# A change to a kernel

A Trainium2 kernel in raw Bass. Each change is traced through the code before it is run; then its result is given, and at the end why.

## The inputs

From the reference program:

~~~python
kernel_name = 'mk_gnn_ffn_d2_gnn_r16_ad7b88'
~~~

The reference program's inputs, by name, type and shape:

~~~text
x: float32 [6250, 256]
src: int32 [100000]
dst: int32 [100000]
edge_weight: float32 [100000]
L0_gnn_W: float32 [256, 256]
L0_gnn_bias: float32 [256]
L0_gnn_gamma: float32 [256]
L0_gnn_beta: float32 [256]
L0_ffn_attention_mask: float32 [8, 1, 1, 256]
L0_ffn_wr: float32 [256, 1]
L0_ffn_br: float32 [1]
L0_ffn_w1: float32 [256, 1024]
L0_ffn_b1: float32 [1024]
L0_ffn_w2: float32 [1024, 256]
L0_ffn_b2: float32 [256]
L1_gnn_W1: float32 [256, 256]
L1_gnn_b1: float32 [256]
L1_gnn_W2: float32 [256, 256]
L1_gnn_b2: float32 [256]
L1_gnn_eps: float32 [1]
L1_gnn_offset: float32 [256]
L1_gnn_scale: float32 [256]
L1_ffn_Wr: float32 [256, 8]
L1_ffn_br: float32 [8]
L1_ffn_ln_g: float32 [8, 256]
L1_ffn_ln_b: float32 [8, 256]
L1_ffn_W1: float32 [8, 256, 1024]
L1_ffn_b1: float32 [8, 1024]
L1_ffn_W2: float32 [8, 1024, 256]
L1_ffn_b2: float32 [8, 256]
~~~

## The kernel

This version passes the check below. Parts that the changes do not touch are left out, as marked.

~~~python
from contextlib import ExitStack, contextmanager
import concourse.bass as bass
from concourse import mybir
ALU = mybir.AluOpType
ACT = mybir.ActivationFunctionType
AX = mybir.AxisListType
F32 = mybir.dt.float32
I32 = mybir.dt.int32
U32 = mybir.dt.uint32
F32R = mybir.dt.float32r
BF16 = mybir.dt.bfloat16
P = 128
# ... lines 13 to 17 left out
E = 100000
EP = 125
EJ = E // EP
GC = 20
NG = EJ // GC
EG = 5
BLK = 6 * GC
NBLK = -(-EJ // BLK)
RUN = 8
TP, TB = 50, 25
RUNS_D = -(-(GC * EP + NT * (RUN - 1)) // (RUN * P))
SLOT_C = RUNS_D * RUN
BIG = 8192
CHUNKS = (E + NT * (P - 1 + RUN - 1)) // P
TRASH = P * CHUNKS
RECORDS = TRASH + RUNS_D * P * RUN
# ... lines 34 to 40 left out
NE = 8
# ... lines 42 to 49 left out
assert EP * EJ == E and NG * GC == EJ and RUNS_D * RUN * P < BIG and CHUNKS % GB == 0 and NT % GROUP == 0 and GROUPS % 2 == 1
assert RUN == 8 and P == 128 and RUNS_D <= 4 and NG <= P and NG % EG == 0 and NT <= TP == 2 * TB and NBLK <= 7 and BLK <= P
class Steps:
    def __init__(self, engine, sem):
        self.engine, self.sem, self.base, self.n = engine, sem, 0, 0
# ... lines 55 to 66 left out
def wait(engine, sem, value):
    if not (isinstance(value, int) and value <= 0):
        engine.wait_ge(sem, value)
def build(nc, x, src, dst, edge_weight, g0_w, g0_bias, g0_gamma, g0_beta, f0_wr, f0_br, f0_w1, f0_b1, f0_w2, f0_b2,
          g1_w1, g1_b1, g1_w2, g1_b2, g1_eps, g1_offset, g1_scale, m_wr, m_br, m_g, m_b, m_w1, m_b1, m_w2, m_b2, out):
    dram = lambda name, shape, dt=F32: nc.dram_tensor(name, shape, dt, kind="Internal").ap()
# ... lines 73 to 79 stand in the diff
    expert_row = dram("expert_row", (P,), I32)
    by_node = lambda a: a[0:(NT - 1) * P, :].rearrange("(t p) d -> p t d", p=P)
    ctx = ExitStack()
    with ctx:
        def sem(name):
            return ctx.enter_context(nc.semaphore(name))
        def sb(name, shape, dt=F32, at=None):
            return (at or ctx).enter_context(nc.sbuf_tensor(name, shape, dt))
        s = Steps(nc.vector, sem("vector_step"))
        dma_open = sem("indirect_dma_open")
        psum = ctx.enter_context(nc.psum_tensor("psum", [P, 8, BANK], F32))
        X = sb("X", [P, NT + 1, D])
        ident = sb("ident", [P, P])
        columns = sb("columns", [P, P])
        before = sb("before", [P, P])
# ... lines 95 to 97 left out
        chunk_tile = sb("chunk_tile", [1, 7 * P], I32)
# ... lines 99 to 102 left out
        expert = sb("expert", [1, P], I32)
        tile_pairs = sb("tile_pairs", [P, 1], I32)
        slot = sb("slot", [P, 2 * NT], I32)
        share = sb("share", [P, NT, 2])
        node_of = sb("node_of", [P, SC], I32)
# ... lines 108 to 113 left out
        def row(of, t):
            return of[:, bass.ds(t, 1), :].rearrange("p a d -> p (a d)")
        def group_rows(of, g):
            return of[:, bass.ts(g, GROUP), :]
# ... lines 118 to 153 left out
        with ExitStack() as scope, nc.Block() as block:
            here = lambda name, shape, dt=F32: sb(name, shape, dt, scope)
            src_i = here("src_i", [P, EJ], I32)
            dst_i = here("dst_i", [P, EJ], I32)
            w_e = here("w_e", [P, EJ])
            tile_b = here("tile_b", [P, EJ], BF16)
            code = here("code", [P, EJ])
            tile_i = code[:].bitcast(I32)
            hot = here("hot", [P, TP, EJ], BF16)
            in_group = here("in_group", [P, EJ])
# ... lines 164 to 168 left out
            col_total = here("col_total", [P, NBLK, TP])
            total = here("total", [P, TP])
            padded_i = here("padded_i", [P, NT], I32)
            padded, upto_run, first_run = here("padded", [P, NT]), here("upto_run", [P, NT]), here("first_run", [P, NT])
            run_slot = here("run_slot", [P, TP])
            base_hi, base_lo = (of[:].bitcast(BF16)[:, 0:EJ] for of in (src_i, dst_i))
            nchunk_i = here("nchunk_i", [P, NT], I32)
# ... lines 176 to 179 left out
            chunk_no = here("chunk_no", [P, 7])
            chunk_tile_f = here("chunk_tile_f", [P, 7])
            chunk_tile_i = here("chunk_tile_i", [P, 7], I32)
            run_no = here("run_no", [P, RUNS_D])
            over = here("over", [P, EJ])
# ... lines 185 to 195 stand in the diff
            small_i = here("small_i", [P, 2 * P + NBLK * NG], I32)
            zero = to_row[:].rearrange("p u j q -> p (u j q)")
            words = 2 * RECORDS // P
            by_row = records.rearrange("(r f) -> r f", f=2)
            src_in, rest_in = sem("src_in"), sem("dst_and_weight_in")
# ... lines 201 to 205 left out
            consts_done, hot_done = sem("consts_done"), sem("hot_done")
            counts_made, counts_kept = sem("counts_made"), sem("counts_kept")
            COLUMN_TOTALS, SAME_GROUP, GROUP_TOTALS, SUMS_OVER_GROUPS, BASES = 1, 2, 3, 5, 6
            COLUMNS_KEPT, GROUPS_KEPT, RUNS_KNOWN = 1, 2, 3
            hi_kept, lo_kept, bases_moved = sem("base_hi_kept"), sem("base_lo_kept"), sem("bases_moved")
# ... lines 211 to 218 stand in the diff
            STATS_PER, XN_FROM, XN_PER = 7, 9, 2
            def columns_of(b):
                return min(BLK, EJ - b * BLK)
            def base_bank(b):
                return psum[0:TP, 4 + b // 4, b % 4 * BLK:b % 4 * BLK + columns_of(b)]
# ... lines 224 to 230 stand in the diff
            @block.sync
            def _(sp):
                sp.dma_start(src_i[0:EP, :], src.rearrange("(p j) -> p j", j=EJ)).then_inc(src_in, 16)
                sp.dma_start(dst_i[0:EP, :], dst.rearrange("(p j) -> p j", j=EJ)).then_inc(rest_in, 16)
                sp.dma_start(w_e[0:EP, :], edge_weight.rearrange("(p j) -> p j", j=EJ)).then_inc(rest_in, 16)
                sp.wait_ge(zero_set, 1)
                sp.dma_start(records.rearrange("(q c) -> q c", q=P), zero[:, 0:words]).then_inc(records_clear, 16)
                left = slots_out[2 * MIN_PAIRS * MT:MTILES * MT, :].rearrange("(h q r) d -> h q (r d)", h=2, q=P)
                for h in range(2):
                    sp.dma_start(left[h], zero[:, 0:(MTILES - 2 * MIN_PAIRS) * MT // (2 * P) * D]).then_inc(slots_clear, 16)
                sp.wait_ge(pads_set, 1)
# ... lines 242 to 252 stand in the diff
                sp.wait_ge(map_moved, 16)
                sp.dma_start(chunk_tile[:], chunk_tile_row.rearrange("(a k) -> a k", a=1)).then_inc(map_moved, 16)
                for t in range(NT):
                    sp.wait_ge(xn_ready, t + 1)
# ... lines 257 to 264 left out
            def _(pool):
                pool.memset(zero, 0.0).then_inc(zero_set, 1)
                pool.iota(small_i[:, 0:P], [[1, P]], base=0, channel_multiplier=0).then_inc(iota_done, 1)
                pool.iota(small_i[:, P:P + 1], [[0, 1]], base=0, channel_multiplier=1).then_inc(iota_done, 1)
                pool.iota(small_i[:, P + 8:P + 15], [[P, 7]], base=0, channel_multiplier=1).then_inc(iota_done, 1)
# ... lines 270 to 285 stand in the diff
                    pool.wait_ge(rec_kept, g + 1)
                    if g >= 1:
                        pool.wait_ge(scattered[(g - 1) % 2], 16 * RUNS_D * ((g - 1) // 2 + 1))
                    pool.sem_inc(dma_open, 1)
                    for d in range(RUNS_D):
# ... lines 291 to 300 stand in the diff
                dve.memset(X[:, NT - 1:NT + 1, :], 0.0).then_inc(pads_set, 1)
                dve.wait_ge(iota_done, 6)
                s(dve.tensor_copy(columns[:], small_i[:, 0:P]))
                s(dve.tensor_copy(part[:], small_i[:, P:P + 1]))
                s(dve.memset(ones_b[:], 1.0))
                s(dve.memset(hot[0:EP, NT:TP, :], 0.0))
                s(dve.tensor_copy(chunk_no[:], small_i[:, P + 8:P + 15]))
                s(dve.tensor_copy(run_no[:], small_i[:, P + 16:P + 16 + RUNS_D]))
                s(dve.tensor_scalar(ident[:], columns[:], part[:, 0:1], None, ALU.is_equal))
                s(dve.tensor_scalar(before[:], columns[:], part[:, 0:1], None, ALU.is_gt))
# ... lines 311 to 314 left out
                s(dve.tensor_scalar(over[:, 0:NBLK * NG], group_v, float(1 - GC), None, ALU.is_ge))
# ... lines 316 to 318 left out
                s(dve.tensor_scalar(over[0:NG, :], in_group[0:NG, :], float(1 - GC), None, ALU.is_ge))
# ... lines 320 to 322 left out
                s(dve.scalar_tensor_tensor(ranker_f[:], ident[:], float(BIG), before[:], ALU.mult, ALU.add))
                s(dve.tensor_scalar(off_edges[:], part[:], float(EP), None, ALU.is_ge))
# ... lines 325 to 330 left out
                s(dve.tensor_scalar(tile_i[0:EP, :], src_i[0:EP, :], 7, None, ALU.logical_shift_right))
                s(dve.tensor_copy(tile_b[0:EP, :], tile_i[0:EP, :]))
                for t in range(NT):
                    dve.tensor_scalar(hot[0:EP, t, :], tile_b[0:EP, :], float(t), None, ALU.is_equal).then_inc(hot_done, 1)
                dve.wait_ge(counts_made, SAME_GROUP)
                s(dve.tensor_tensor(earlier[0:BLK, :], psum[0:BLK, 1, 0:BLK], before[0:BLK, 0:BLK], ALU.mult))
                dve.wait_ge(rest_in, 32)
                s(dve.tensor_scalar(src_i[0:EP, :], src_i[0:EP, :], P - 1, None, ALU.bitwise_and))
                s(dve.scalar_tensor_tensor(code[0:EP, :], dst_i[0:EP, :], float(P), src_i[0:EP, :], ALU.mult, ALU.add))
                dve.wait_ge(counts_made, COLUMN_TOTALS)
                whole = EJ // BLK
# ... lines 342 to 346 left out
                dve.tensor_copy(total[0:NG, :], psum[0:NG, 2, 0:TP]).then_inc(counts_kept, 1)
                dve.wait_ge(counts_kept, GROUPS_KEPT)
                s(dve.tensor_scalar(padded_i[0:NG, :], total[0:NG, 0:NT], float(RUN - 1), None, ALU.add))
                s(dve.tensor_scalar(padded_i[0:NG, :], padded_i[0:NG, :], 3, None, ALU.logical_shift_right))
# ... lines 351 to 353 left out
                dve.tensor_scalar(run_slot[0:NG, 0:NT], first_run[0:NG, :], float(RUN), None, ALU.mult).then_inc(counts_kept, 1)
                dve.wait_ge(counts_kept, RUNS_KNOWN)
                dve.wait_ge(counts_made, SUMS_OVER_GROUPS)
                s(dve.tensor_scalar(nchunk_i[:], psum[:, 3, 0:NT], float(P - 1 + RUN - 1), None, ALU.add))
                s(dve.tensor_scalar(nchunk_i[:], nchunk_i[:], 7, None, ALU.logical_shift_right))
# ... lines 359 to 363 left out
                for bank, n in ((4, 4 * BLK), (5, EJ - 4 * BLK)):
                    at = slice((bank - 4) * 4 * BLK, (bank - 4) * 4 * BLK + n)
                    dve.tensor_tensor(base_lo[0:TP, at], psum[0:TP, bank, 0:n], base_hi[0:TP, at], ALU.subtract).then_inc(lo_kept, 1)
# ... lines 367 to 371 left out
                def spread_edges(k):
                    n = chunk_groups(k)
                    dve.tensor_tensor(spread[0:NG, 0:n, :], edges[0:NG, :].unsqueeze(1).to_broadcast([NG, n, 2 * (NT + 1)]),
                                      ident[0:NG, EG * k:EG * k + n].unsqueeze(2).to_broadcast([NG, n, 2 * (NT + 1)]),
                                      ALU.mult).then_inc(spread_ready, 1)
                def place_runs(k):
                    n = chunk_groups(k)
                    dve.wait_ge(edges_spread, k + 1)
                    of = psum[:, 7, 0:n * 2 * (NT + 1)].rearrange("p (g e) -> p g e", g=n)
                    four = [P, n, RUNS_D, NT + 1]
                    reached = over[:, 0:n * RUNS_D * (NT + 1)].rearrange("p (g d t) -> p g d t", g=n, d=RUNS_D)
                    s(dve.tensor_tensor(reached, of[:, :, 0:NT + 1].unsqueeze(2).to_broadcast(four),
                                        run_no[:].unsqueeze(1).unsqueeze(3).to_broadcast(four), ALU.is_le))
                    s(dve.tensor_tensor(reached, reached, of[:, :, NT + 1:2 * (NT + 1)].unsqueeze(2).to_broadcast(four), ALU.mult))
                    s(dve.tensor_reduce(moved[:, 0:n, :], reached, AX.X, ALU.add))
                    dve.scalar_tensor_tensor(place[:, EG * k:EG * k + n, :], run_no[:].unsqueeze(1).to_broadcast([P, n, RUNS_D]), float(RUN),
                                             moved[:, 0:n, :], ALU.mult, ALU.add).then_inc(placed, 1)
                spread_edges(0)
                s(dve.tensor_tensor(passed, chunk_no[:].unsqueeze(2).to_broadcast([P, 7, NT]),
                                    upto[:].unsqueeze(1).to_broadcast([P, 7, NT]), ALU.is_ge))
                s(dve.tensor_reduce(chunk_tile_f[:], passed, AX.X, ALU.add))
                dve.tensor_scalar(chunk_tile_i[:], chunk_tile_f[:], float(NT - 1), None, ALU.min).then_inc(map_ready, 1)
                place_runs(0)
# ... lines 395 to 419 stand in the diff
                        spread_edges(g // EG + 1)
                    if g % EG == 2 and g // EG + 1 < NG // EG:
                        place_runs(g // EG + 1)
                    if g < NT // STATS_PER:
# ... lines 424 to 433 left out
            @block.scalar
            def _(act):
                act.wait_ge(counts_made, BASES)
                act.copy(base_hi[0:TP, 0:4 * BLK], psum[0:TP, 4, 0:4 * BLK]).then_inc(hi_kept, 1)
# ... lines 438 to 447 stand in the diff
                        act.wait_ge(scale_ready, 1)
                    for t in tiles_in(g):
                        if t >= 4:
                            act.wait_ge(stored[t % 4], 16 * (t // 4))
# ... lines 452 to 454 left out
            def _(pe):
                for t in range(NT):
                    pe.wait_ge(hot_done, t + 1)
                    for b in range(NBLK):
                        ins = pe.matmul(psum[0:columns_of(b), 0, b * 64 + t:b * 64 + t + 1], hot[0:EP, t, b * BLK:b * BLK + columns_of(b)],
                                        ones_b[0:EP, :], start=True, stop=True)
# ... lines 461 to 464 left out
                for b in range(NBLK):
                    n = columns_of(b)
                    ins = pe.matmul(psum[0:NG, 2, 0:TP], group_of[0:n, b, :], col_total[0:n, b, :], start=b == 0, stop=b == NBLK - 1)
                ins.then_inc(counts_made, 1)
                pe.wait_ge(counts_kept, GROUPS_KEPT)
                pe.matmul(psum[0:NG, 2, 64:64 + TP], before[0:NG, 0:NG], total[0:NG, :], start=True, stop=True).then_inc(counts_made, 1)
                pe.matmul(psum[:, 3, 0:TP], ones[0:NG, :], total[0:NG, :], start=True, stop=True).then_inc(counts_made, 1)
# ... lines 472 to 484 left out
                def rank(g):
                    if g >= 2:
                        pe.wait_ge(slots_read, g - 1)
                    for b in range(2):
                        ins = pe.matmul(psum[:, 2 * (g % 2) + b, 0:GC * TB].rearrange("p (j t) -> p t j", t=TB), ranker[0:EP + 2, :],
# ... lines 490 to 512 stand in the diff
        complete = sb("complete", [1, STEPS], at=graph)
        finished = sb("finished", [1, STEPS + 1], at=graph)
        finish_tile = sb("finish_tile", [1, STEPS + 2], I32, at=graph)
        def edge_fields(scope, name):
            return (sb(name + "source", [P, CHUNKS], I32, at=scope), sb(name + "local", [P, CHUNKS], at=scope), sb(name + "weight", [P, CHUNKS], at=scope))
        field_scope = ctx.enter_context(ExitStack())
        source, local, weight = edge_fields(field_scope, "e0_")
        with ExitStack() as scope, nc.Block() as block:
            here = lambda name, shape, dt=F32: sb(name, shape, dt, scope)
            rows = here("rows", [P, 7, 2 * P])
            code_i, local_i = here("code_i", [P, 4 * P], I32), here("local_i", [P, 4 * P], I32)
            rows_in = [sem("rows_in0"), sem("rows_in1")]
            turned, ends_made, weights_made, fields_out = (sem(w) for w in ("fields_turned", "ends_made", "weights_made", "fields_out"))
# ... lines 526 to 529 left out
            def _(sp):
# ... lines 531 to 535 left out
                for of, to in zip((source, local, weight), kept_fields):
                    sp.dma_start(to, of[:]).then_inc(fields_out, 16)
                sp.wait_ge(fields_out, 48)
            @block.tensor
            def _(pe):
                for b in range(7):
                    if b % 4 == 0:
                        pe.wait_ge(rows_in[b // 4], 64 if b == 0 else 48)
                    for f in range(2):
                        ins = pe.transpose(psum[:, 2 * f + b // 4, b % 4 * P:b % 4 * P + rows_of(b)],
                                           rows[0:rows_of(b), b, :].rearrange("p (q f) -> p f q", f=2)[:, f, :],
                                           ident[0:rows_of(b), 0:rows_of(b)])
                    if b in (3, 6):
                        ins.then_inc(turned, 1)
            @block.vector
            def _(dve):
                for h, (lo, hi) in enumerate(HALVES):
                    dve.wait_ge(turned, h + 1)
# ... lines 554 to 557 left out
                    dve.tensor_scalar(source[:, lo:hi], code_i[:, 0:n], 7, None, ALU.logical_shift_right).then_inc(ends_made, 1)
                    s(dve.tensor_scalar(local_i[:, 0:n], code_i[:, 0:n], P - 1, None, ALU.bitwise_and))
                    dve.tensor_copy(local[:, lo:hi], local_i[:, 0:n]).then_inc(ends_made, 1)
            @block.scalar
            def _(act):
                for h, (lo, hi) in enumerate(HALVES):
                    act.wait_ge(turned, h + 1)
                    act.copy(weight[:, lo:hi], psum[:, 2 + h, 0:hi - lo]).then_inc(weights_made, 1)
        class FinishedTile:
            def __init__(self, here, name):
                self.rows = here("rows", [P, D])
                self.staged, self.turned = sem(name + "staged"), sem(name + "tile_turned")
            def stage(self, act, k, t):
                wait(act, self.turned, k)
                act.copy(self.rows[:], row(A, t)).then_inc(self.staged, 1)
            def turn(self, pe, k, bank_free, times):
                wait(pe, bank_free, times)
                pe.wait_ge(self.staged, k + 1)
                for i in range(KD):
                    ins = pe.transpose(psum[:, 7, i * P:(i + 1) * P], self.rows[:, i * P:(i + 1) * P], ident[:])
                ins.then_inc(self.turned, 1)
        class NodeRows:
            def __init__(self, here):
# ... lines 581 to 584 left out
                self.xt_out, self.across, self.made, self.made_out = (sem("g0_" + w) for w in ("xt_out", "across", "made", "made_out"))
# ... lines 586 to 590 left out
            def keep_turned(self, act, k):
                act.wait_ge(self.tile.turned, k + 1)
                act.copy(self.xt[:].rearrange("p k n -> p (k n)"), psum[:, 7, 0:D]).then_inc(self.xt_out, 1)
            def first_product(self, pe, k):
# ... lines 595 to 599 left out
                ins.then_inc(self.across, 1)
# ... lines 601 to 605 left out
            def count(self, dve, k, t):
                dve.wait_ge(self.across, k + 1)
# ... lines 608 to 613 left out
            def keep_result(self, act, k, t):
                act.wait_ge(self.made, k + 1)
                act.sem_inc(dma_open, 1)
                act.copy(row(A, t), psum[:, 7, 0:D]).then_inc(self.made_out, 1)
        class GraphTiles:
# ... lines 619 to 642 left out
            def keep_turned(self, act, k):
                act.wait_ge(self.tile.turned, k + 1)
                act.copy(self.xt[:].rearrange("p k n -> p (k n)"), psum[:, 7, 0:D]).then_inc(self.xt_out, 1)
# ... lines 646 to 686 left out
            def add_offset(self, dve):
                dve.wait_ge(self.loaded, self.LOADS * 16)
                for g in range(GROUPS):
                    ins = dve.tensor_tensor(group_rows(X, g), group_rows(X, g), self.offset[:].unsqueeze(1).to_broadcast([P, GROUP, D]),
# ... lines 691 to 706 left out
        def aggregate(rows, name, through_mlp, source, local, weight):
# ... lines 708 to 710 left out
            with ExitStack() as scope, nc.Block() as block:
# ... lines 712 to 718 left out
                def sums_of(c):
                    return psum[:, c // 2 % BANKS, c % 2 * D:(c % 2 + 1) * D]
# ... lines 721 to 746 left out
                def _(dve):
                    def make_routes(n, g):
                        u = n % 2
                        for j in range(g * GSEM, (g + 1) * GSEM):
                            ins = dve.tensor_scalar(route[:, u, j, :], columns[:], local[:, n * GB + j:n * GB + j + 1],
                                                    weight[:, n * GB + j:n * GB + j + 1], ALU.is_equal, ALU.mult)
                        ins.then_inc(routed, 1)
                    def add_sums(n, g):
# ... lines 755 to 760 left out
                        for j in range(GSEM):
# ... lines 762 to 766 left out
                            dve.tensor_tensor(to, to, sums_of(c), ALU.add).then_inc(added, 1)
# ... lines 768 to 798 left out
                def _(pe):
                    pe.wait_ge(tiles_of.loaded, tiles_of.LOADS * 16 if through_mlp else 16)
                    for n in range(STEPS):
                        u = n % 2
                        for g in range(GROUPS_OF):
                            pe.wait_ge(routed, n * GROUPS_OF + g + 1)
                            pe.wait_ge(gathered[u][g], (uses + n // 2 + 1) * (16 * GSEM))
                            for j in range(g * GSEM, (g + 1) * GSEM):
# ... lines 807 to 809 left out
                                ins = pe.matmul(sums_of(c), route[:, u, j, :], got[:, u, j, :], start=True, stop=True)
# ... lines 811 to 871 left out
        class Turn:
            def __init__(self, name, scope, groups=2):
                self.ring = sb(name + "ring", [P, groups, GROUP, D], at=scope)
                self.ready, self.turned, self.out = sem(name + "ring_ready"), sem(name + "turned"), sem(name + "turned_out")
# ... lines 876 to 879 left out
            def turn(self, pe, g, u, m, again):
# ... lines 881 to 884 left out
                for k in range(KD):
                    ins = pe.transpose(psum[:, m, k * P:(k + 1) * P], self.ring[:, u, m, k * P:(k + 1) * P], ident[:])
                ins.then_inc(self.turned, 1)
        class TokenWeights:
# ... lines 889 to 902 left out
            def split_high(self, act):
                act.wait_ge(self.loaded, 64)
                act.copy(self.w1_hi[:], self.ht[:]).then_inc(self.high, 1)
                act.copy(self.w2_hi[:], self.w2[:]).then_inc(self.high, 1)
                act.copy(self.b2_hi[:], self.b2[:]).then_inc(self.high, 1)
                act.copy(self.ones_r[:], ones[0:1, :]).then_inc(self.high, 1)
# ... lines 909 to 917 left out
        with ExitStack() as scope, nc.Block() as block:
# ... lines 919 to 930 left out
            def _(sp):
                for to, of in ((gamma, g0_gamma), (beta, g0_beta), (bias, g0_bias)):
                    sp.dma_start(to[:], of).then_inc(params, 16)
# ... lines 934 to 938 left out
            def _(act):
# ... lines 940 to 943 left out
                def turn_out(g, u, again):
                    for m in range(GROUP):
                        act.wait_ge(turn.turned, g * GROUP + (m + 1))
                        act.copy(AT[:, :, bass.ds((g * GROUP + m) * P, P)], psum[:, m, 0:D].rearrange("p (k n) -> p k n", k=KD)
# ... lines 948 to 967 left out
            def _(dve):
# ... lines 969 to 980 left out
                for v, of in enumerate((gain, shift)):
                    for k in range(KD):
                        ins = dve.tensor_scalar(diagonal[:, v, k, :], ident[:], of[:, k:k + 1], None, ALU.mult)
                ins.then_inc(diagonal_ready, 1)
                dve.wait_ge(coef_rows, 1)
                gain_row, shift_row = (psum[:, 7, v * D:(v + 1) * D].unsqueeze(1).to_broadcast([P, GROUP, D]) for v in range(2))
# ... lines 987 to 996 left out
                def normalise(g, u, again):
                    if again:
                        dve.wait_ge(turn.turned, g * GROUP - GROUP)
# ... lines 1000 to 1002 left out
                    dve.tensor_tensor(scored[:], turn.ring[:, u, :, :], wr[:].unsqueeze(1).to_broadcast([P, GROUP, D]),
                                      ALU.mult).then_inc(score_step, 1)
                    dve.wait_ge(score_step, 2 * g + 1)
                    dve.tensor_reduce(wgt[:, bass.ts(g, GROUP)], scored[:], AX.X, ALU.add).then_inc(score_step, 1)
# ... lines 1007 to 1009 left out
        class TopK:
            STEPS = 36
            def __init__(self, scope):
                here = lambda what, shape, dt=F32: sb("topk_" + what, shape, dt, scope)
                self.valid, self.sign, self.key = here("valid", [P, NT]), here("sign", [P, NT], I32), here("key", [P, NT], I32)
                self.half_i, self.hi, self.lo = here("half_i", [P, NT], I32), here("hi", [P, NT]), here("lo", [P, NT])
# ... lines 1016 to 1029 left out
            def search(self, dve, s):
# ... lines 1031 to 1039 left out
                w_i = wgt[:].bitcast(I32)
                s(dve.tensor_scalar(sign[:], w_i, 31, -(1 << 31), ALU.arith_shift_right, ALU.bitwise_or))
                s(dve.tensor_tensor(key[:], w_i, sign[:], ALU.bitwise_xor))
                s(dve.tensor_scalar(half_i[:], key[:], 16, 0xFFFF, ALU.logical_shift_right, ALU.bitwise_and))
                s(dve.tensor_copy(hi[:], half_i[:]))
                s(dve.tensor_scalar(half_i[:], key[:], 0xFFFF, None, ALU.bitwise_and))
# ... lines 1046 to 1049 left out
                def find(keys, T, at):
                    s(dve.memset(T[:], 0.0))
                    with s.loop(0, 16, 3) as b:
# ... lines 1053 to 1055 left out
                        dve.wait_ge(counted_all, b + (at + 1))
# ... lines 1057 to 1063 left out
                s(dve.tensor_scalar(equal[:], hi[:], self.T_hi[:, 0:1], None, ALU.is_equal))
# ... lines 1065 to 1067 left out
                s(dve.tensor_scalar(equal[:], lo[:], self.T_lo[:, 0:1], None, ALU.is_equal))
# ... lines 1069 to 1081 left out
        with ExitStack() as scope, nc.Block() as block:
# ... lines 1083 to 1091 left out
            QUARTER = HB * MT // 4
# ... lines 1093 to 1095 left out
            def rounds(engine, start, work):
                def at(n, u):
# ... lines 1098 to 1102 left out
                for n in range(start, 2):
                    work(n, n >= 0, at(n, n % 2))
                with engine.Fori(1, SEARCH_UNITS // 2) as i:
                    for u in range(2):
                        work(2 * i + u, True, at(2 * i + u, u))
                for n in range(SEARCH_UNITS - 1, SEARCH_UNITS + 1):
                    work(n, n < SEARCH_UNITS, at(n, n % 2))
                with engine.Fori((SEARCH_UNITS + 1) // 2, UNITS // 2 - 1) as i:
                    for u in range(2):
                        work(2 * i + u, False, at(2 * i + u, u))
                for n in range(UNITS - 3, UNITS):
                    work(n, False, at(n, n % 2))
            @block.tensor
            def _(pe):
                def work(n, searching, part):
                    if part(1):
                        m, u = part(1)
                        pe.wait_ge(x_ready, m + 1)
                        for b in range(HB):
                            wait(pe, hid_out, m * HB + (b - 3))
                            for k in range(KD):
                                at_w = slice((k * HB + b) * P, (k * HB + b + 1) * P)
# ... lines 1125 to 1129 left out
                    if part(0):
                        m, u = part(0)
                        pe.wait_ge(h_split, (m + 1) * 4)
                        for j in range(2):
                            wait(pe, made_out, 2 * m + (j - 1))
                            for b in range(HB):
                                at_h = slice(b * MT + j * P, b * MT + (j + 1) * P)
                                at_w = slice(b * D, (b + 1) * D)
# ... lines 1138 to 1143 left out
            def _(act):
                def work(n, searching, part):
                    if part(2):
                        m, u = part(2)
                        wait(act, hid, HB * (m - 1))
                        act.copy(xt_hi[:, u, :, :], AT[:, :, bass.ts(m, MT)]).then_inc(x_hi_ready, 1)
                    if part(1):
                        m, u = part(1)
                        wait(act, made, 2 * (m - 1))
                        for q in range(4):
# ... lines 1154 to 1158 left out
                            of = slice(q * QUARTER, (q + 1) * QUARTER)
                            act.wait_ge(hid_out, m * HB + (q + 1) * (HB // 4))
                            act.copy(ht_hi[:, u, of], ht[:, of]).then_inc(h_hi, 1)
                    if part(0):
                        m, u = part(0)
                        act.wait_ge(x_ready, m + 1)
                        for j in range(2):
                            act.wait_ge(made, 2 * m + (j + 1))
                            act.copy(AT[:, :, bass.ts(2 * m + j, P)],
# ... lines 1168 to 1170 left out
            def _(pool):
                def work(n, searching, part):
# ... lines 1173 to 1177 left out
                    if part(1):
                        m, u = part(1)
                        for q in range(4):
                            of = slice(q * QUARTER, (q + 1) * QUARTER)
                            pool.wait_ge(h_hi, 4 * m + (q + 1))
                            pool.tensor_tensor(ht_lo[:, u, of], ht[:, of], ht_hi[:, u, of], ALU.subtract).then_inc(h_split, 1)
# ... lines 1184 to 1201 left out
        with ExitStack() as scope, nc.Block() as block:
            fields_in = sem("fields_in")
            eps1 = sb("eps1", [P, 1], at=scope)
# ... lines 1205 to 1209 left out
            def _(sp):
                sp.dma_start(eps1[:], g1_eps.partition_broadcast(P)).then_inc(eps_in, 16)
                for to, of in zip((source, local, weight), kept_fields):
                    sp.dma_start(to[:], of).then_inc(fields_in, 16)
# ... lines 1214 to 1237 left out
        with ExitStack() as scope, nc.Block() as block:
            here = lambda what, shape, dt=F32: sb("r_" + what, shape, dt, scope)
            C = 2 * NT
# ... lines 1241 to 1244 left out
            hot = here("hot", [P, NT, 2, NE])
# ... lines 1246 to 1252 left out
            ntile_i, ntile = here("ntile_i", [P, NE], I32), here("ntile", [P, NE])
            tiles_upto, first = here("tiles_upto", [P, NE]), here("first", [P, NE])
            at = here("at", [P, C, NE])
            slot_f = here("slot_f", [P, C])
            past, exp_f, exp_i = here("past", [P, NE]), here("exp_f", [P, 1]), here("exp_i", [P, 1], I32)
# ... lines 1258 to 1267 left out
            hot_ready, ranked = sem("r_hot"), sem("r_ranked")
# ... lines 1269 to 1288 left out
            def _(act):
# ... lines 1290 to 1292 left out
                def turn_out(g, u, again):
                    for m in range(GROUP):
                        act.wait_ge(turn.turned, g * GROUP + (m + 1))
                        if again or u:
                            act.wait_ge(scored, g * GROUP + (m + 1 - GROUP))
                        act.copy(xr[:, m, :], psum[:, m, 0:D]).then_inc(turn.out, 1)
# ... lines 1299 to 1305 left out
            def _(pe):
# ... lines 1307 to 1321 left out
                for h in range(2):
                    part_of = flat[:, h * NT * NE:(h + 1) * NT * NE]
                    pe.matmul(psum[:, 3 + h, 0:NT * NE], before[:], part_of, start=True, stop=True).then_inc(ranked, 1)
                    pe.matmul(psum[:, 5 + h, 0:NT * NE], ones[:], part_of, start=True, stop=True).then_inc(ranked, 1)
# ... lines 1326 to 1334 left out
            def _(dve):
# ... lines 1336 to 1368 left out
                dve.tensor_tensor(top[:], top[:], pick[:].unsqueeze(2).to_broadcast([P, NT, 2]), ALU.subtract).then_inc(exp_ask, 1)
                dve.wait_ge(ranked, 4)
# ... lines 1371 to 1392 left out
                def hots(g, u, again):
# ... lines 1394 to 1400 left out
                    dve.tensor_tensor(is_hi[:, u, :, :], columns[:, 0:SC].unsqueeze(1).to_broadcast([P, 2 * GROUP, SC]),
                                      slot_hi[:, bass.ts(g, 2 * GROUP)].unsqueeze(2).to_broadcast([P, 2 * GROUP, SC]),
                                      ALU.is_equal).then_inc(hots_ready, 1)
# ... lines 1404 to 1419 left out
        with ExitStack() as scope, nc.Block() as block:
# ... lines 1421 to 1438 left out
            turned, x_ready = sem("e_turned"), sem("e_x_ready")
# ... lines 1440 to 1442 left out
            QUARTER = HB * MT // 4
            def rounds(engine, start, work, loop=None):
                def at(n, u, left):
# ... lines 1446 to 1482 left out
            def _(pool):
                def work(part):
                    if part(3):
                        m, u = part(3)
                        wait(pool, turned, m - 1)
# ... lines 1488 to 1501 left out
            def _(pe):
                def work(part):
# ... lines 1504 to 1515 left out
                    if part(2):
# ... lines 1517 to 1523 left out
                        ins.then_inc(turned, 1)
# ... lines 1525 to 1538 left out
            def _(dve):
                def work(part):
                    if part(1):
                        m, u = part(1)
                        wait(dve, made, 2 * (m - 1))
                        for q in range(4):
                            of = slice(q * QUARTER, (q + 1) * QUARTER)
                            dve.wait_ge(hid_out, m * HB + (q + 1) * (HB // 4))
                            s(dve.tensor_copy(ht_hi[:, u, of], ht[:, of]))
                            dve.tensor_tensor(ht_lo[:, u, of], ht[:, of], ht_hi[:, u, of], ALU.subtract).then_inc(h_split, 1)
                    if part(2):
                        m, u = part(2)
                        one = expert_of(dve, m)
                        dve.wait_ge(turned, m + 1)
# ... lines 1553 to 1574 left out
            def _(act):
                def work(part):
                    if part(2):
# ... lines 1578 to 1580 left out
                        act.copy(w1_hi[:, u, :], w1[:]).then_inc(w1_hi_ready, 1)
# ... lines 1582 to 1595 left out
                    if part(1):
# ... lines 1597 to 1599 left out
                        act.copy(w2_hi[:, u, :], w2[:]).then_inc(w2_hi_ready, 1)
# ... lines 1601 to 1672 left out
~~~

## The check

Each version is built for the chip and then run in the instruction-level simulator with its race detector on. The run must end, and the outputs must be finite and agree with the reference within bounds. A version can fail by a data race, a semaphore race, a deadlock, NaN or inf, wrong values, a read of memory that it has not written, or a refusal by the build. The simulator fills memory that was never written with NaN and refuses most reads of bytes that still belong to an earlier tile.

## Change 1, to the kernel above

~~~diff
--- before.py
+++ after.py
@@ -73,7 +73,6 @@
     table = [dram("table0", (NT * P, D)), dram("table1", (NT * P, D))]
     records = dram("records", (2 * RECORDS,))
     kept_fields = [dram("edge_source", (P, CHUNKS), I32), dram("edge_local", (P, CHUNKS)), dram("edge_weights", (P, CHUNKS))]
-    base_rows = dram("base_rows", (2, TP * EJ), BF16)
     chunk_tile_row = dram("chunk_tile_row", (7 * P,), I32)
     expert_table = dram("expert_table", (NT * P, D))
     slots_out = dram("slots_out", (MTILES * MT, D))
@@ -185,11 +184,11 @@
             passed = over[:, 0:7 * NT].rearrange("p (k t) -> p k t", t=NT)
             moved = here("moved", [P, EG, RUNS_D])
             place = here("place", [P, NG, RUNS_D], I32)
-            slot_f = here("slot_f", [P, GC])
-            slot_i, row_i, high_i, column_i = (here(w, [P, GC], I32) for w in ("slot_i", "row_i", "high_i", "column_i"))
+            slot_i, row_i, high_i, column_i = (here(w, [P, 2, GC], I32) for w in ("slot_i", "row_i", "high_i", "column_i"))
             to_row = here("to_row", [P, 2, GC, P])
             to_column = here("to_column", [P, 2, GC, SLOT_C], BF16)
             value = here("value", [P, 2, GC, 2, SLOT_C])
+            across = here("across", [2 * SLOT_C, 2, P])
             rec = here("rec", [P, 2, RUNS_D, RUN, 2])
             xn = here("xn", [P, 4, D])
             minus_mean = here("minus_mean", [P, NT])
@@ -211,8 +210,8 @@
             map_ready, map_moved = sem("map_ready"), sem("map_moved")
             spread_ready, edges_spread, placed = sem("spread_ready"), sem("edges_spread"), sem("placed")
             ranked, slots_read = sem("ranked"), sem("slots_read")
-            to_row_ready, to_column_ready, valued = sem("to_row_ready"), sem("to_column_ready"), sem("valued")
-            permuted, rec_kept = sem("permuted"), sem("rec_kept")
+            to_row_ready = sem("to_row_ready")
+            permuted, across_kept, turned, rec_kept = (sem(w) for w in ("permuted", "across_kept", "records_turned", "rec_kept"))
             scattered = [sem("scattered0"), sem("scattered1")]
             scale_ready, xn_ready = sem("x_scale_ready"), sem("xn_ready")
             stored = [sem(f"xn_stored{u}") for u in range(4)]
@@ -224,7 +223,7 @@
             def chunk_groups(k):
                 return min(EG, NG - EG * k)
             def sums_of(u):
-                return psum[:, 5 + u, 0:2 * SLOT_C]
+                return psum[0:2 * SLOT_C, 5 + u, 0:P]
             def tiles_in(g):
                 first = max(0, g - XN_FROM) * XN_PER
                 return range(first, min(NT, first + XN_PER)) if g >= XN_FROM else range(0)
@@ -242,11 +241,9 @@
                 sp.dma_start(X[:, 0:NT - 1, :], by_node(x)).then_inc(x_loaded, 16)
                 sp.dma_start(X[0:NLAST, NT - 1, :], x[(NT - 1) * P:N, :]).then_inc(x_loaded, 16)
                 sp.wait_ge(hi_kept, 2)
-                sp.dma_start(base_rows[0].rearrange("(t j) -> t j", j=EJ), base_hi[0:TP, :]).then_inc(bases_moved, 16)
+                sp.dma_start(hot[EP:EP + 1, :, :], base_hi[0:TP, :]).then_inc(bases_moved, 16)
                 sp.wait_ge(lo_kept, 2)
-                sp.dma_start(base_rows[1].rearrange("(t j) -> t j", j=EJ), base_lo[0:TP, :]).then_inc(bases_moved, 16)
-                sp.wait_ge(bases_moved, 32)
-                sp.dma_start(hot[EP:EP + 2, :, :].rearrange("p t j -> p (t j)"), base_rows).then_inc(bases_moved, 16)
+                sp.dma_start(hot[EP + 1:EP + 2, :, :], base_lo[0:TP, :]).then_inc(bases_moved, 16)
                 sp.wait_ge(map_ready, 1)
                 sp.dma_start(chunk_tile_row.rearrange("(k p) -> p k", p=P), chunk_tile_i[:],
                              allow_slow_non_contiguous=True).then_inc(map_moved, 16)
@@ -270,16 +267,7 @@
                 pool.iota(small_i[:, P + 16:P + 16 + RUNS_D], [[P, RUNS_D]], base=0, channel_multiplier=1).then_inc(iota_done, 1)
                 pool.iota(small_i[:, 2 * P:2 * P + NBLK * NG], [[-BLK, NBLK], [GC, NG]], base=0, channel_multiplier=-1).then_inc(iota_done, 1)
                 pool.iota(tile_i, [[-1, EJ]], base=0, channel_multiplier=GC).then_inc(iota_done, 1)
-                pool.wait_ge(rest_in, 32)
                 pool.wait_ge(records_clear, 16)
-                def give_values(g):
-                    u, at = g % 2, slice(g * GC, (g + 1) * GC)
-                    pool.wait_ge(to_column_ready, g + 1)
-                    if g >= 2:
-                        pool.wait_ge(permuted, g - 1)
-                    for f, of in enumerate((code, w_e)):
-                        pool.tensor_tensor(value[0:EP, u, :, f, :], to_column[0:EP, u, :, :],
-                                           of[0:EP, at].unsqueeze(2).to_broadcast([EP, GC, SLOT_C]), ALU.mult).then_inc(valued, 1)
                 def scatter(g):
                     if g % EG == 0:
                         pool.wait_ge(placed, g // EG + 1)
@@ -291,10 +279,7 @@
                         pool.indirect_dma_start(
                             by_row, bass.IndirectOffsetOnAxis(ap=place[:, g, d:d + 1].bitcast(U32), axis=0),
                             rec[:, g % 2, d, :, :].rearrange("p i f -> p (i f)"), None).then_inc(scattered[g % 2], 16)
-                give_values(0)
                 for g in range(NG):
-                    if g + 1 < NG:
-                        give_values(g + 1)
                     scatter(g)
             @block.vector
             def _(dve):
@@ -395,25 +380,29 @@
                 dve.wait_ge(records_clear, 16)
                 dve.wait_ge(slots_clear, 32)
                 dve.wait_ge(x_loaded, 32)
+                def read_slots(g):
+                    u = g % 2
+                    dve.wait_ge(ranked, g + 1)
+                    dve.tensor_reduce(slot_i[0:EP, u, :], psum[0:EP, 2 * u:2 * u + 2, 0:GC * TB].rearrange("p b (j t) -> p j b t", t=TB),
+                                      AX.XY, ALU.max).then_inc(slots_read, 1)
                 for g in range(NG):
                     u = g % 2
-                    dve.wait_ge(ranked, g + 1)
-                    dve.tensor_reduce(slot_f[0:EP, :], psum[0:EP, 2 * u:2 * u + 2, 0:GC * TB].rearrange("p b (j t) -> p j b t", t=TB),
-                                      AX.XY, ALU.max).then_inc(slots_read, 1)
-                    dve.wait_ge(slots_read, g + 1)
-                    s(dve.tensor_copy(slot_i[0:EP, :], slot_f[0:EP, :]))
-                    dve.tensor_scalar(row_i[0:EP, :], slot_i[0:EP, :], 3, P - 1, ALU.logical_shift_right, ALU.bitwise_and)
-                    s(dve.tensor_scalar(high_i[0:EP, :], slot_i[0:EP, :], 7, 3 * RUN, ALU.logical_shift_right, ALU.bitwise_and))
-                    s(dve.scalar_tensor_tensor(column_i[0:EP, :], slot_i[0:EP, :], RUN - 1, high_i[0:EP, :],
-                                               ALU.bitwise_and, ALU.bitwise_or))
-                    if g >= 2:
-                        dve.wait_ge(valued, 2 * (g - 1))
-                    dve.tensor_tensor(to_column[0:EP, u, :, :], column_i[0:EP, :].unsqueeze(2).to_broadcast([EP, GC, SLOT_C]),
-                                      columns[0:EP, 0:SLOT_C].unsqueeze(1).to_broadcast([EP, GC, SLOT_C]),
-                                      ALU.is_equal).then_inc(to_column_ready, 1)
+                    if u == 0:
+                        read_slots(g)
+                        read_slots(g + 1)
+                        dve.wait_ge(slots_read, g + 2)
+                        dve.tensor_scalar(row_i[0:EP], slot_i[0:EP], 3, P - 1, ALU.logical_shift_right, ALU.bitwise_and)
+                        s(dve.tensor_scalar(high_i[0:EP], slot_i[0:EP], 7, 3 * RUN, ALU.logical_shift_right, ALU.bitwise_and))
+                        s(dve.scalar_tensor_tensor(column_i[0:EP], slot_i[0:EP], RUN - 1, high_i[0:EP], ALU.bitwise_and, ALU.bitwise_or))
+                    s(dve.tensor_tensor(to_column[0:EP, u, :, :], column_i[0:EP, u, :].unsqueeze(2).to_broadcast([EP, GC, SLOT_C]),
+                                        columns[0:EP, 0:SLOT_C].unsqueeze(1).to_broadcast([EP, GC, SLOT_C]), ALU.is_equal))
                     if g >= 2:
                         dve.wait_ge(permuted, g - 1)
-                    dve.tensor_tensor(to_row[0:EP, u, :, :], row_i[0:EP, :].unsqueeze(2).to_broadcast([EP, GC, P]),
+                    at = slice(g * GC, (g + 1) * GC)
+                    for f, of in enumerate((code, w_e)):
+                        dve.tensor_tensor(value[0:EP, u, :, f, :], to_column[0:EP, u, :, :],
+                                          of[0:EP, at].unsqueeze(2).to_broadcast([EP, GC, SLOT_C]), ALU.mult)
+                    dve.tensor_tensor(to_row[0:EP, u, :, :], row_i[0:EP, u, :].unsqueeze(2).to_broadcast([EP, GC, P]),
                                       columns[0:EP, :].unsqueeze(1).to_broadcast([EP, GC, P]),
                                       ALU.is_equal).then_inc(to_row_ready, 1)
                     if g % EG == 0 and g // EG + 1 < NG // EG:
@@ -438,10 +427,12 @@
                 act.copy(base_hi[0:TP, 4 * BLK:EJ], psum[0:TP, 5, 0:EJ - 4 * BLK]).then_inc(hi_kept, 1)
                 for g in range(NG):
                     act.wait_ge(permuted, g + 1)
+                    act.copy(across[:, g % 2, :], sums_of(g % 2)).then_inc(across_kept, 1)
+                    act.wait_ge(turned, g + 1)
                     if g >= 2:
                         act.wait_ge(scattered[g % 2], 16 * RUNS_D * (g // 2))
                     act.copy(rec[:, g % 2, :, :, :].rearrange("p d i f -> p f (d i)"),
-                             sums_of(g % 2).rearrange("p (f c) -> p f c", f=2)).then_inc(rec_kept, 1)
+                             psum[:, 4, 0:2 * SLOT_C].rearrange("p (f c) -> p f c", f=2)).then_inc(rec_kept, 1)
                     if g == NT // STATS_PER - 1:
                         row_root(act, 1)
                     if g == XN_FROM:
@@ -490,23 +481,26 @@
                                         hot[0:EP + 2, b * TB:(b + 1) * TB, g * GC:(g + 1) * GC], start=True, stop=True)
                     ins.then_inc(ranked, 1)
                 edges_of(0)
-                pe.wait_ge(bases_moved, 48)
+                pe.wait_ge(bases_moved, 32)
                 rank(0)
                 rank(1)
                 for g in range(NG):
                     u = g % 2
                     pe.wait_ge(to_row_ready, g + 1)
-                    pe.wait_ge(valued, 2 * (g + 1))
                     if g >= 2:
-                        pe.wait_ge(rec_kept, g - 1)
+                        pe.wait_ge(across_kept, g - 1)
                     for j in range(GC):
-                        ins = pe.matmul(sums_of(u), to_row[0:EP, u, j, :], value[0:EP, u, j, :, :].rearrange("p f c -> p (f c)"),
+                        ins = pe.matmul(sums_of(u), value[0:EP, u, j, :, :].rearrange("p f c -> p (f c)"), to_row[0:EP, u, j, :],
                                         start=j == 0, stop=j == GC - 1)
                     ins.then_inc(permuted, 1)
                     if g + 2 < NG:
                         rank(g + 2)
                     if g % EG == 0 and g // EG + 1 < NG // EG:
                         edges_of(g // EG + 1)
+                    pe.wait_ge(across_kept, g + 1)
+                    if g >= 1:
+                        pe.wait_ge(rec_kept, g)
+                    pe.transpose(psum[:, 4, 0:2 * SLOT_C], across[:, u, :], ident[0:2 * SLOT_C, 0:2 * SLOT_C]).then_inc(turned, 1)
         AT = sb("AT", [P, KD, UNITS * MT], at=graph)
         A = AT[:].rearrange("p k n -> p (k n)").rearrange("p (t d) -> p t d", d=D)
         node_stats = sb("node_stats", [P, KD, NT + 1, 6], at=graph)
~~~

### Trace

**Step 1, inventory.**
- DRAM `base_rows` goes.
- `slot_f` goes. `slot_i`, `row_i`, `high_i` and `column_i` gain a dimension of 2. `across` [2*SLOT_C, 2, P] is new.
- Semaphores `to_column_ready` and `valued` go; `across_kept` and `turned` come.
- `sums_of` becomes `psum[0:2 * SLOT_C, 5 + u, 0:P]`.
- SP moves `base_hi` and `base_lo` straight into `hot` rows EP and EP+1.
- Pool loses the `rest_in` wait and `give_values`.
- DVE reads slots in pairs and makes `value` itself.
- ACT copies sums to `across`, then bank 4 to `rec`.
- PE waits `bases_moved` 32, swaps the matmul operands, and transposes into bank 4.

**Step 2, sizes.** EJ=800, NG=40, EG=5, NBLK=7. NT is in omitted lines; RUNS_D is at most 4, so 2*SLOT_C is at most 64. At RUNS_D=3 it is 48, used below. Both fit the partitions, and the 128 fp32 output columns take 512 bytes of one bank.

**Step 3, base DMAs.** Does `hot[EP:EP + 1, :, :]` match its source? It is [1,50,800] against [50,800], both bf16 with 40000 elements and t-major order. Without the unit dimension the shapes agree. The destination partition comes from dim 0, and later dims stay in row 125; the second DMA fills row 126. That is legal by the Trainium skill's DMA rules. Whether the builder wants equal rank is not stated, so a small doubt remains.

Sources: `hi_kept` 2 covers both ACT copies, and `lo_kept` 2 covers both DVE subtractions. Nothing printed rewrites the views of `src_i` and `dst_i` afterwards. The DMA destinations are rows 125 and 126, while DVE and the counting matmuls use `hot[0:EP...]`. No overlap exists. Two increments of 16 make exactly 32, so `pe.wait_ge(bases_moved, 32)` means that both landed. The first `rank`, with its `[0:EP + 2]` operands, comes after it.

**Step 4, paired slots.** Can DVE ask for a rank that PE cannot issue? At g=0 it waits `ranked` 1 and 2; PE issues `rank(0)` and `rank(1)` before its loop. At g=2 it waits for 4, which is `rank(3)` in PE trip 1, needing `to_row_ready` 2 from DVE trip 1. At g=38 it needs 40, which comes from PE trip 37, fed by DVE trip 37. In the other direction, `rank(g+2)` waits `slots_read` g+1: `rank(4)` waits 3, given at DVE g=2 before its `to_row`. Banks 0,1 and 2,3 are therefore read before each overwrite.

The reduction now writes int32. The op is max over exact integers below 2^24, so conversion changes no value. It is not an accumulation by add, though the builder's check is not printed. `wait_ge(slots_read, g + 2)` orders both halves before the shifts.

**Step 5, shifts.** `row_i[0:EP]` leaves two dims whole. Its write has no step, but `s` on `high_i` and `column_i` comes later on DVE, whose queue is strict FIFO per the Trainium skill's PSUM page, with later ops waited for. Trip g+1 reuses `column_i[.., 1, :]` and `row_i[.., 1, :]`, still intact. At g=2 the rewrite follows `slots_read` 4, from reductions behind the previous `to_row`. This holds.

**Step 6, value.** Who orders `w_e` and `code` now that Pool's `rest_in` wait is gone? DVE has its own `dve.wait_ge(rest_in, 32)` earlier and makes `code` itself under `s`. `to_column` is written under `s` before being multiplied. For reuse, `dve.wait_ge(permuted, g - 1)` precedes both value writes: at g=2, `permuted` 1 means that matmuls of trip 0 ended. PE lost its `valued` wait. The two value ops carry no increment, but `to_row` follows them on DVE and increments `to_row_ready`; completion on this FIFO engine covers them, as with the single `routed` increment after a row of ops in `make_routes`. `zero` aliases `to_row`; its DMA readers are covered by `records_clear` 16 and `slots_clear` 32, still on DVE. Pool writes no `value` any more, so its removed waits leave no access unguarded.

**Step 7, product.** Stationary is `value` [125,48], moving is `to_row` [125,128], both fp32, giving out[48,128] = value.T @ to_row. That is the transpose of the old result. The group opens with `start=j == 0` and runs 20 matmuls; the interleaved groups are in other banks.

**Step 8, bank 5/6 and across.** ACT trip g waits `permuted` g+1, copies, then increments `across_kept`. PE trip 2 rewrites bank 5 after `across_kept` 1, which is copy 0. At trip 39 it waits 38, copy 37, the last user of bank 6. `across[:, 0]` is rewritten at ACT trip 2, after ACT waited `turned` 1 in trip 0. Every read of `across` by PE follows `across_kept` g+1.

**Step 9, bank 4.** Is bank 4 free of the bases? ACT's read precedes `hi_kept`, DVE's precedes `lo_kept`, and both precede `bases_moved` 32. Later, transpose g waits `rec_kept` g: transpose 1 waits 1, so the bank has been read out. ACT reads after `turned` g+1. DVE reads banks 0-3 and 7 in printed loop lines, so no collision appears. The transpose takes [48,128] with `ident[0:48, 0:48]`, fp32 throughout, out [128,48]; `(f c)` matches the column order 2*24, and `rec` gets the same layout as before. All 128 partitions are written.

**Step 10, deadlock.** PE trip g now ends on `across_kept` g+1 and `rec_kept` g. In trip 0, `permuted` 1 precedes it, ACT copies, PE transposes, and ACT keeps `rec`. In trip 7, ACT waits `scattered[1]` for scatter 5, which needs `placed` 2; `place_runs(1)` runs at DVE g=2 from `edges_of(1)`, issued in PE trip 0 before its new waits. Scatter 5 also needs `rec_kept` 6, ACT trip 5.

At g=9 ACT waits `scale_ready` after `rec_kept` 10. PE can still finish the matmuls and rank(12) of trip 10, so DVE can run trips to 11. The producer is in omitted lines; the stats end with `g < NT // STATS_PER`, at most 7 trips, suggesting a time well before 11, but the line cannot be checked. ACT's g=6 `row_root` needs only DVE progress, which trip 6 can make. The last trip, 39, has no rank, and its transpose waits `across_kept` 40 and `rec_kept` 39, both reachable.

**Step 11, space and names.** Growth is 4*80 + 1024 - 80 = 1264 bytes per partition; the total cannot be formed because many tensors are omitted. The local `turned` and `across` are bound before use; later blocks rebind `turned` only afterwards. The semaphore string is `records_turned`, distinct from the printed ones.

**Step 12, weighing.** No printed line leaves an unordered access or a wrong value. The riskiest new access is the bank 4 overwrite, closed by `pe.wait_ge(rec_kept, g)`. The remaining doubts are builder checks: unequal rank in the base DMAs, the int32 max reduction, and space. The forecast is a pass.

Verdict before the run: it passes the check (chance of passing: 79 in 100).

### Result

The version passed the check. It also gave the right result on a Trainium2 chip.

## Why change 1 passed

A near version failed with a data race:

~~~text
RaceCondition: Single-core race (core 0)
WRITE(to_column) without proper synchronization with prior op READ(to_column) which is DVE instruction #249, but this WRITE is only synchronized with DVE instructions through #247.
Prior Instruction I-1060 : DVE TensorTensor out=[dt.float32@value_set+24:[[1920, 125], [48, 20], [1, 24]]] in=[dt.float32@to_column_set:[[480, 125], [1, 480]], dt.float32@w_e_set+200:[[800, 125], [1, 20], [0, 24]]] op=AluOpType.mult 
[cut]
~~~

From that version to this one:

~~~diff
--- before.py
+++ after.py
@@ -187,5 +187,5 @@
             slot_i, row_i, high_i, column_i = (here(w, [P, 2, GC], I32) for w in ("slot_i", "row_i", "high_i", "column_i"))
             to_row = here("to_row", [P, 2, GC, P])
-            to_column = here("to_column", [P, GC, SLOT_C])
+            to_column = here("to_column", [P, 2, GC, SLOT_C], BF16)
             value = here("value", [P, 2, GC, 2, SLOT_C])
             across = here("across", [2 * SLOT_C, 2, P])
@@ -395,5 +395,5 @@
                         s(dve.tensor_scalar(high_i[0:EP], slot_i[0:EP], 7, 3 * RUN, ALU.logical_shift_right, ALU.bitwise_and))
                         s(dve.scalar_tensor_tensor(column_i[0:EP], slot_i[0:EP], RUN - 1, high_i[0:EP], ALU.bitwise_and, ALU.bitwise_or))
-                    s(dve.tensor_tensor(to_column[0:EP, :, :], column_i[0:EP, u, :].unsqueeze(2).to_broadcast([EP, GC, SLOT_C]),
+                    s(dve.tensor_tensor(to_column[0:EP, u, :, :], column_i[0:EP, u, :].unsqueeze(2).to_broadcast([EP, GC, SLOT_C]),
                                         columns[0:EP, 0:SLOT_C].unsqueeze(1).to_broadcast([EP, GC, SLOT_C]), ALU.is_equal))
                     if g >= 2:
@@ -401,5 +401,5 @@
                     at = slice(g * GC, (g + 1) * GC)
                     for f, of in enumerate((code, w_e)):
-                        dve.tensor_tensor(value[0:EP, u, :, f, :], to_column[0:EP, :, :],
+                        dve.tensor_tensor(value[0:EP, u, :, f, :], to_column[0:EP, u, :, :],
                                           of[0:EP, at].unsqueeze(2).to_broadcast([EP, GC, SLOT_C]), ALU.mult)
                     dve.tensor_tensor(to_row[0:EP, u, :, :], row_i[0:EP, u, :].unsqueeze(2).to_broadcast([EP, GC, P]),
~~~

The easiest place to break is the rewrite of `to_column` on DVE. Its readers are the two `value` ops of a trip, and neither increments a semaphore. Only the `to_row` op after them does, through `to_row_ready`. In trip 11, as in most odd trips, no printed wait stands between the previous trip's `value` ops and the new `to_column` write; where `place_runs` ends the previous trip (g = 2, 12, 22, 32), the waits of its `s` steps do.

The near version had one copy. Its message names the reader `value_set+24` with `w_e_set+200`, so SLOT_C is 24 and, at 20 per trip, g is 10. The unordered write is therefore likely that of trip 11. DVE was known finished only through #247, and the read is #249.

`to_column[0:EP, u, :, :]` puts the reader of the same half two trips back. For trip 11 that is trip 9. At trip 10 `read_slots(11)` waits `ranked` 12. PE issues `rank(11)` in its trip 9, after `to_row_ready` 10, which the trip 9 `to_row` gives behind its `value` ops. Even trips take the same wait directly.

The deciding rule comes from the message: a DVE rewrite must be synchronized with the earlier DVE read, and queue order alone does not satisfy the checker. Whether the near version goes wrong on a chip is not run.

The trace in hindsight. The forecast was right, but the trace closed this risk only in part. Step 6 handled `to_column` with "written under `s` before being multiplied", which is read-after-write. It never asked about the rewrite against the earlier `value` reads, where the near version failed. Step 4 did set out the chain that protects it, `ranked` 4 from `rank(3)` after `to_row_ready` 2, but used it only for deadlock. The 1264 bytes, the `ranked` 40 at g=38 and the `across_kept` 38 at trip 39 recount correctly, and the message bears out RUNS_D=3. The result settles the doubts on unequal DMA rank, the int32 max reduction, space, and the `scale_ready` producer, which rested on left-out lines.

To carry over. When work moves onto one engine and its ops lose their increments, check each reused scratch buffer for rewrite after read. Trace a semaphore path from the last reader to the next write for odd and even trips separately.
